# Step schedule of the shared `misc` bank and of the FFN phases retimed, with the `xT` evacuation moved from VectorE to ScalarE

A Trainium2 kernel in raw Bass, reviewed for correctness before it was run.

## The reference

~~~python
import numpy as np
import jax
import jax.numpy as jnp
def _softmax(x, axis=-1):
    return jax.nn.softmax(x, axis=axis)
def _gelu(x):
    return jax.nn.gelu(x, approximate=True)
def _silu(x):
    return jax.nn.silu(x)
def _sigmoid(x):
    return jax.nn.sigmoid(x)
def _layernorm(x, axis=-1, eps=1e-05):
    m = jnp.mean(x, axis=axis, keepdims=True)
    v = jnp.var(x, axis=axis, keepdims=True)
    return (x - m) / jnp.sqrt(v + eps)
def _scatter_add(tgt, idx, src, axis=0):
    return tgt.at[idx].add(src)
def _segment_sum(src, seg, n):
    return jax.ops.segment_sum(src, seg, n)
kernel_name = 'mk_flamingo_gated_d1_seqx_r4_5eb448'
def setup_inputs(seed: int=0):
    np.random.seed(seed)
    _w = jnp.asarray
    def _rec_inputs():
        import jax
        import jax.numpy as jnp
        _rk = jax.random.key(seed)
        x = -0.0002928 + 1 * jax.random.normal(jax.random.fold_in(_rk, 1), (16, 128, 512), jnp.float32)
        _lenS = 128 - jax.random.randint(jax.random.fold_in(_rk, 7), (16,), 0, max(1, 128 // 4) + 1, jnp.int32)
        _lenS2 = 128 - jax.random.randint(jax.random.fold_in(_rk, 8), (16,), 0, max(1, 128 // 4) + 1, jnp.int32)
        _ctx_2048P = jax.random.normal(jax.random.fold_in(_rk, 11), (16, 16, 512), jnp.float32)
        _ctx_2048c = jax.random.dirichlet(jax.random.fold_in(_rk, 511), 0.3 * jnp.ones((16,), jnp.float32), (16, 128))
        _ctx_2048t = jnp.einsum('bsk,bkd->bsd', _ctx_2048c, _ctx_2048P)
        _ctx_2048t = _ctx_2048t * jax.lax.rsqrt(jnp.mean(jnp.square(_ctx_2048t)) + 1e-12) * 0.953939
        ctx_2048 = -1.39393e-06 + 0.999914 * (_ctx_2048t + 0.3 * jax.random.normal(jax.random.fold_in(_rk, 611), (16, 128, 512), jnp.float32))
        _g = jax.random.normal(jax.random.fold_in(_rk, 9001), (2, 1), jnp.float32)
        _g = jnp.sign(_g) * jnp.maximum(jnp.abs(_g), 1.0) + (_g == 0) * 1.0
        g_xattn = _g[0]
        g_ffn = _g[1]
        return (x, ctx_2048, g_xattn, g_ffn)
    x, ctx_2048, g_xattn, g_ffn = _rec_inputs()
    def _L0_xattn_setup():
        import math
        import jax, jax.numpy as jnp
        import numpy as np
        N_HEADS = 8
        CHANNELS = 128
        K_CH = CHANNELS // N_HEADS
        THETA = 10000.0
        def _rope_freqs(length, dim):
            inv_freq = 1.0 / THETA ** (jnp.arange(0, dim, 2, dtype=jnp.float32) / dim)
            f = jnp.arange(length, dtype=jnp.float32)[:, None] * inv_freq[None, :]
            return jnp.concatenate([f, f], axis=-1)
        def _apply_rotary(pos, t):
            half = t.shape[-1] // 2
            rot = jnp.concatenate([-t[..., half:], t[..., :half]], axis=-1)
            return t * jnp.cos(pos) + rot * jnp.sin(pos)
        def _proj(inp, W, b):
            return jnp.einsum('oc,bct->bot', W, inp) + b[None, :, None]
        key = jax.random.key(seed)
        ks = jax.random.split(key, 10)
        B, C, T = (4, CHANNELS, 512)
        bound = math.sqrt(6.0 / (C + C))
        def w(k):
            return jax.random.uniform(k, (C, C), jnp.float32, -bound, bound)
        return {'x': jax.random.normal(ks[0], (B, C, T), jnp.float32), 'c': jax.random.normal(ks[1], (B, C, T), jnp.float32), 'Wq': w(ks[2]), 'bq': jnp.zeros((C,), jnp.float32), 'Wk': w(ks[3]), 'bk': jnp.zeros((C,), jnp.float32), 'Wv': w(ks[4]), 'bv': jnp.zeros((C,), jnp.float32), 'Wo': w(ks[5]), 'bo': jnp.zeros((C,), jnp.float32)}
    _L0_xattn_all = _L0_xattn_setup()
    _L0_xattn_in = {k: v for k, v in _L0_xattn_all.items() if k in ('Wq', 'bq', 'Wk', 'bk', 'Wv', 'bv', 'Wo', 'bo')}
    del _L0_xattn_all
    def _L0_ffn_setup():
        import jax, jax.numpy as jnp
        import numpy as np
        D_MODEL = 512
        D_EXPERT = 2048
        EPS = 1e-08
        def ternary_quant(w):
            scale = jnp.mean(jnp.abs(w)) + EPS
            q = jnp.clip(jnp.round(w / scale), -1.0, 1.0) * scale
            return w + jax.lax.stop_gradient(q - w)
        key = jax.random.key(seed)
        k_x, k_up, k_gate, k_down = jax.random.split(key, 4)
        std_in = 1.0 / np.sqrt(D_MODEL)
        std_exp = 1.0 / np.sqrt(D_EXPERT)
        return {'x': jax.random.normal(k_x, (4, 512, D_MODEL), dtype=jnp.float32), 'W_up': jax.random.normal(k_up, (D_EXPERT, D_MODEL), dtype=jnp.float32) * std_in, 'W_gate': jax.random.normal(k_gate, (D_EXPERT, D_MODEL), dtype=jnp.float32) * std_in, 'W_down': jax.random.normal(k_down, (D_MODEL, D_EXPERT), dtype=jnp.float32) * std_exp}
    _L0_ffn_all = _L0_ffn_setup()
    _L0_ffn_in = {k: v for k, v in _L0_ffn_all.items() if k in ('W_up', 'W_gate', 'W_down')}
    del _L0_ffn_all
    return {'x': x, 'ctx_2048': ctx_2048, 'g_xattn': g_xattn, 'g_ffn': g_ffn, 'L0_xattn_Wq': _L0_xattn_in['Wq'], 'L0_xattn_bq': _L0_xattn_in['bq'], 'L0_xattn_Wk': _L0_xattn_in['Wk'], 'L0_xattn_bk': _L0_xattn_in['bk'], 'L0_xattn_Wv': _L0_xattn_in['Wv'], 'L0_xattn_bv': _L0_xattn_in['bv'], 'L0_xattn_Wo': _L0_xattn_in['Wo'], 'L0_xattn_bo': _L0_xattn_in['bo'], 'L0_ffn_W_up': _L0_ffn_in['W_up'], 'L0_ffn_W_gate': _L0_ffn_in['W_gate'], 'L0_ffn_W_down': _L0_ffn_in['W_down']}
def reference(x, ctx_2048, g_xattn, g_ffn, L0_xattn_Wq, L0_xattn_bq, L0_xattn_Wk, L0_xattn_bk, L0_xattn_Wv, L0_xattn_bv, L0_xattn_Wo, L0_xattn_bo, L0_ffn_W_up, L0_ffn_W_gate, L0_ffn_W_down):
    import jax
    import jax.numpy as jnp
    def _L0_xattn_ref(x, c, Wq, bq, Wk, bk, Wv, bv, Wo, bo):
        import math
        import jax, jax.numpy as jnp
        import numpy as np
        N_HEADS = 8
        CHANNELS = 128
        K_CH = CHANNELS // N_HEADS
        THETA = 10000.0
        def _rope_freqs(length, dim):
            inv_freq = 1.0 / THETA ** (jnp.arange(0, dim, 2, dtype=jnp.float32) / dim)
            f = jnp.arange(length, dtype=jnp.float32)[:, None] * inv_freq[None, :]
            return jnp.concatenate([f, f], axis=-1)
        def _apply_rotary(pos, t):
            half = t.shape[-1] // 2
            rot = jnp.concatenate([-t[..., half:], t[..., :half]], axis=-1)
            return t * jnp.cos(pos) + rot * jnp.sin(pos)
        def _proj(inp, W, b):
            return jnp.einsum('oc,bct->bot', W, inp) + b[None, :, None]
        b, _, t_t = x.shape
        t_s = c.shape[2]
        q_emb = _rope_freqs(t_t, K_CH)
        k_emb = _rope_freqs(t_s, K_CH)
        def split_heads(t):
            return t.reshape(b, N_HEADS, K_CH, t.shape[2]).transpose(0, 1, 3, 2)
        q = split_heads(_proj(x, Wq, bq))
        k = split_heads(_proj(c, Wk, bk))
        v = split_heads(_proj(c, Wv, bv))
        q = _apply_rotary(q_emb, q)
        k = _apply_rotary(k_emb, k)
        scores = jnp.einsum('bhtc,bhsc->bhts', q, k) / math.sqrt(K_CH)
        p_attn = jax.nn.softmax(scores, axis=-1)
        out = jnp.einsum('bhts,bhsc->bhtc', p_attn, v)
        out = out.transpose(0, 1, 3, 2).reshape(b, N_HEADS * K_CH, t_t)
        return _proj(out, Wo, bo)
    def _L0_ffn_ref(x, W_up, W_gate, W_down):
        import jax, jax.numpy as jnp
        import numpy as np
        D_MODEL = 512
        D_EXPERT = 2048
        EPS = 1e-08
        def ternary_quant(w):
            scale = jnp.mean(jnp.abs(w)) + EPS
            q = jnp.clip(jnp.round(w / scale), -1.0, 1.0) * scale
            return w + jax.lax.stop_gradient(q - w)
        wu = ternary_quant(W_up)
        wg = ternary_quant(W_gate)
        wd = ternary_quant(W_down)
        up = jnp.einsum('bsd,ed->bse', x, wu)
        gate = jnp.einsum('bsd,ed->bse', x, wg)
        hidden = jax.nn.silu(up) * gate
        return jnp.einsum('bse,de->bsd', hidden, wd)
    x = x + jnp.tanh(g_xattn[0]) * _L0_xattn_ref(_layernorm(x, axis=-1), ctx_2048, L0_xattn_Wq, L0_xattn_bq, L0_xattn_Wk, L0_xattn_bk, L0_xattn_Wv, L0_xattn_bv, L0_xattn_Wo, L0_xattn_bo)
    x = x + jnp.tanh(g_ffn[0]) * _L0_ffn_ref(_layernorm(x, axis=-1), L0_ffn_W_up, L0_ffn_W_gate, L0_ffn_W_down)
    return x
_drawn_inputs = setup_inputs
def setup_inputs(seed=0):
    import zlib
    import numpy as np
    out = dict(_drawn_inputs(seed))
    spreads = {'L0_xattn_bq': (0.0, 0.431),
     'L0_xattn_bk': (0.0, 0.8),
     'L0_xattn_bv': (0.0, 0.1),
     'L0_xattn_bo': (0.0, 0.1)}
    factors = {}
    for name, (base, spread) in spreads.items():
        noise = np.random.default_rng([zlib.crc32(name.encode()), seed]).standard_normal(out[name].shape)
        drawn = base * np.exp(spread * noise) if base else spread * noise
        out[name] = jnp.asarray(drawn.astype(out[name].dtype))
    for name, factor in factors.items():
        out[name] = (out[name] * factor).astype(out[name].dtype)
    return out
~~~

## The kernel before

This version passed the check below.

Parts that the change does not touch are left out, as marked.

~~~python
import numpy as np
import concourse.bass as bass
from concourse import mybir
from contextlib import ExitStack
BATCH, CH, SEQ = 16, 128, 512
HEADS = 8
HD = CH // HEADS
EXPERT = 2048
P = 128
TT = SEQ // P
ET = EXPERT // P
GROUP = HEADS // 2
PAIR = 2
PAIRS = BATCH // PAIR
TILES = HEADS * TT
QUADS = TILES // GROUP
QK_SCALE = 16.0
SHIFT = QK_SCALE * QK_SCALE
XN_SCALE = 2048.0
HID_SCALE = 16.0
LAG = 6
SMALL = 5 * CH + 5
MAGIC = 1.5 * 2.0 ** 23
SHIFT_ROW = 96
LN_EPS = 1e-5
TERNARY_EPS = 1e-8
S_OT1, S_OBACK, S_ROW1, S_WO = 4, 7, 8, 9
S_QPROJ, S_KPROJ, S_VPROJ, S_XT0, S_XT1, S_OT0, S_ROW0 = 11, 13, 15, 17, 19, 22, 24
W_ABS_AT = ((-2, 16), (-1, 17), (0, 28))
W_SUM_AT = ((-2, 21), (-1, 21), (1, 1))
W_SCALE_AT = ((-2, 22), (-1, 22), (1, 2))
W_ROUND_AT = ((-2, 24), (-1, 24), (1, 4))
W_QUANT_AT = ((-1, 6), (0, 8), (1, 16))
S_FFN = 20
def flamingo_block(nc, x, ctxt, attn_weights, rotary, wupT, wgateT, wdownT, out):
    f32, f16 = mybir.dt.float32, mybir.dt.float16
    ALU, ACT, AX = mybir.AluOpType, mybir.ActivationFunctionType, mybir.AxisListType
    ctx = ExitStack()
    with ctx:
        def sb(name, shape, dt=f32):
            return ctx.enter_context(nc.sbuf_tensor(name, shape, dt))
        def sem(name):
            return ctx.enter_context(nc.semaphore(name))
        arena = sb("arena", [P, 16384])
        stage_a = arena[:, 0:8192]
        stage_b = arena[:, 8192:16384]
        w_up = sb("w_up", [P, TT, EXPERT], f16)
        w_gate = sb("w_gate", [P, TT, EXPERT], f16)
        w_down = arena[:, 12288:16384].bitcast(f16).rearrange("p (t d) -> p t d", t=ET)
        hid = arena[:, 0:4096].bitcast(f16).rearrange("p (e l r) -> p e l r", e=ET, l=2)
        x1_res = arena[:, 4096:5120].rearrange("p (b t) -> p b t", b=PAIR)
        y_out = arena[:, 5120:6144].rearrange("p (b t) -> p b t", b=PAIR)
        xT = arena[:, 6144:7168].bitcast(f16).rearrange("p (t l r) -> p t l r", t=TT, l=2)
        th = arena[:, 7168:7680].rearrange("p (b r) -> p b r", b=2)
        hu = arena[:, 7680:7936]
# ... lines 56 to 65 left out
        q_hl, k_hl = sb("q_hl", [P, 2, SEQ], f16), sb("k_hl", [P, 2, SEQ], f16)
        v_sb = [sb(f"v_sb{i}", [P, TT, HEADS, 2 * HD]) for i in range(2)]
        o_raw = sb("o_raw", [P, 2, SEQ])
        o_tok = sb("o_tok", [P, TT, CH])
        o_ch = sb("o_ch", [P, SEQ])
        attn = sb("attn", [P, SEQ])
# ... lines 72 to 97 left out
        q_scr = nc.dram_tensor("q_scr", [2, P, SEQ], f16, kind="Internal").ap()
        k_scr = nc.dram_tensor("k_scr", [2, P, SEQ], f16, kind="Internal").ap()
        def bank(name):
            return ctx.enter_context(nc.psum_tensor(name, [P, 512], f32))
# ... lines 102 to 105 left out
        ff_ps = [bank("ff_ps0"), bank("ff_ps1")]
        misc16 = misc[:, :].bitcast(f16)
        consts_set, ident_set = sem("consts_set"), sem("ident_set")
        small_loaded, tables_loaded, dve_small = sem("small_loaded"), sem("tables_loaded"), sem("dve_small")
# ... lines 110 to 113 left out
        abs_done, wsum_ready, wscale_done, winv_done = (sem(n) for n in ("abs_done", "wsum_ready", "wscale_done", "winv_done"))
        rounded, clipped_above, quant_done = sem("rounded"), sem("clipped_above"), sem("quant_done")
        xin_loaded = [sem("xin_loaded0"), sem("xin_loaded1")]
        cin_loaded = [sem("cin_loaded0"), sem("cin_loaded1")]
# ... lines 118 to 125 left out
        st_loaded = [sem("st_loaded0"), sem("st_loaded1")]
        mx_ready, mx_done, max16_done, maxT_ready, max_row_done = (sem(n) for n in ("mx_ready", "mx_done", "max16_done", "maxT_ready", "max_row_done"))
        row_loaded = [sem("row_loaded0"), sem("row_loaded1")]
        st_ready, exp_done, pv_done, o_copied = (sem(n) for n in ("st_ready", "exp_done", "pv_done", "o_copied"))
        oT_ready, rec_done, o_tok_done, ob_ready, o_ch_done = (sem(n) for n in ("oT_ready", "rec_done", "o_tok_done", "ob_ready", "o_ch_done"))
        wo_ready, attn_done, x1_done = sem("wo_ready"), sem("attn_done"), sem("x1_done")
        bn2_done, mv2_done, rstd2_step, xn2_done, xhi_done, xlo_done = (sem(n) for n in ("bn2_done", "mv2_done", "rstd2_step", "xn2_done", "xhi_done", "xlo_done"))
        xT_ready, xT_done = sem("xT_ready"), sem("xT_done")
        ug_ready, tanh_done, hu_done, hb_done, hhi_done, hlo_done = (sem(n) for n in ("ug_ready", "tanh_done", "hu_done", "hb_done", "hhi_done", "hlo_done"))
        x1_moved, y_ready, y_done = sem("x1_moved"), sem("y_ready"), sem("y_done")
        out_written = [sem("out_written0"), sem("out_written1")]
# ... lines 137 to 145 left out
        def carry_wait(eng):
            eng.sem_inc(passed, 1)
        def exists(b, count=BATCH):
            return not isinstance(b, int) or 0 <= b < count
        def is_at(b, n):
            return isinstance(b, int) and b == n
        def pairs(eng, iteration, last=PAIRS - 2):
            for p in (-1, 0, 1):
                for e in range(PAIR):
                    iteration(p, e)
            with eng.Fori(2, last + 1) as p:
                for e in range(PAIR):
                    iteration(p, e)
            for p in range(last + 1, PAIRS + 2):
                for e in range(PAIR):
                    iteration(p, e)
        def up_gate_span(S):
            n = 6 * (S - S_FFN)
            return range(max(n, 0), max(min(n + 6, 16 * ET), 0))
        def ffn_tile_at(S):
            done = [n // 16 for n in up_gate_span(S) if n % 16 == 15]
            return done[0] if done else None
        @block.tensor
        def _(pe):
            MM, TR = nc.tensor.matmul, nc.tensor.transpose
# ... lines 171 to 176 left out
            def iteration(p, e):
                b = PAIR * p + e
                for s in range(TILES):
                    S = TILES * e + s
                    if exists(b):
# ... lines 182 to 187 left out
                        MM(st_ps[s % 2][:, :], k_st[e][0:SHIFT_ROW + 1, h, P * j:P * j + P], q_st[e][0:SHIFT_ROW + 1, h, :],
                           start=True, stop=True).then_inc(st_ready, 1)
                    mb, m = (b, s + TILES - LAG) if s < LAG else (b + 1, s - LAG)
                    me = e if s < LAG else 1 - e
                    if exists(mb):
                        if m == 0 and (is_at(mb, 0) or is_at(mb, 1)):
                            pe.wait_ge(consts_set, 6)
                            pe.wait_ge(rows_zero, 4)
                        if m == 0:
                            wait(pe, st_loaded[me], 128 * (p + 2 if e else p + 1))
                        h, j = m // TT, m % TT
                        wait(pe, mx_done, TILES * mb + m - 1)
                        MM(mx_ps[m % 2][:, :], q_st[me][0:SHIFT_ROW, h, P * j:P * j + P],
                           k_st[me][0:SHIFT_ROW, h, :], start=True, stop=True).then_inc(mx_ready, 1)
                    if exists(p - 1, PAIRS):
                        for n in up_gate_span(S):
                            t, r = n // 16, n % 16
                            if n == 0:
                                wait(pe, xT_done, 2 * p)
                                if is_at(p, 1):
                                    pe.wait_ge(quant_done, 24)
                            if n == 0:
                                wait(pe, y_done, 2 * (p - 1) - 1)
                            if n == 16:
                                wait(pe, y_done, 2 * (p - 1))
                            if r == 0:
                                wait(pe, hb_done, ET * (p - 1) + t - 1)
                            w, c = (w_up, 0) if r < 8 else (w_gate, 256)
                            k, hl = (r % 8) // 2, r % 2
                            mm = MM(ff_ps[t % 2][:, c:c + 256], w[:, k, P * t:P * t + P], xT[:, k, hl, :],
                                    start=(r % 8 == 0), stop=(r % 8 == 7))
                            if r == 15:
                                mm.then_inc(ug_ready, 1)
                    if exists(p - 2, PAIRS) and S < 16:
                        for n in range(4 * S, 4 * S + 4):
                            i, t, hl = n // 32, (n % 32) // 2, n % 2
                            if n % 32 == 0:
                                wait(pe, hb_done, ET * (p - 1))
                            if i == 0 and hl == 0:
                                wait(pe, hlo_done, ET * (p - 2) + t + 1)
                            mm = MM(ff_ps[i][:, :], hid[:, t, hl, P * i:P * i + P], w_down[:, t, :],
                                    start=(n % 32 == 0), stop=(n % 32 == 31))
                        if n % 32 == 31:
                            mm.then_inc(y_ready, 1)
                    qb_, k = (b, (s - 5) // 4) if s >= 5 else (b - 1, QUADS - 1)
                    if s % 4 == 1 and exists(qb_):
                        ve = e if s >= 5 else 1 - e
                        g, j = k // 4, k % 4
                        wait(pe, exp_done, TILES * qb_ + 4 * k + 4)
                        if k == 0:
                            wait(pe, v_done, qb_ + 1)
                            if is_at(qb_, 0):
                                pe.wait_ge(v_ones, 2)
                        if k % 4 == 0:
                            wait(pe, o_copied, 2 * qb_ + g)
                        for a in range(GROUP):
                            mm = MM(pv_ps[32 * a:32 * a + 32, :], v_sb[ve][:, j, GROUP * g + a, :],
                                    probs[:, (4 * k + a) % 8, :], start=(j == 0), stop=(j == TT - 1))
                        mm.then_inc(pv_done, 1)
                    if (s == S_OT1 and exists(b - 1)) or (s == S_OT0 and exists(b)):
                        ob, g = (b - 1, 1) if s == S_OT1 else (b, 0)
                        wait(pe, o_copied, 2 * ob + g + 1)
                        if g:
                            wait(pe, o_tok_done, 2 * ob + g)
                            wait(pe, max_row_done, 2 * (ob + 1) + 1, 2 * BATCH)
                        else:
                            wait(pe, v_done, b + 2, BATCH)
                            wait(pe, attn_done, b)
                            if e == 0:
                                wait(pe, xT_done, 2 * p)
                        for j in range(TT):
                            mm = TR(misc[:, P * j:P * j + P], o_raw[:, g, P * j:P * j + P], ident[:, :])
                        mm.then_inc(oT_ready, 1)
                    if s == S_OBACK and exists(b - 1):
                        wait(pe, o_tok_done, 2 * b)
                        for j in range(TT):
                            mm = TR(misc[:, P * j:P * j + P], o_tok[:, j, :], ident[:, :])
                        mm.then_inc(ob_ready, 1)
                    if (s == S_ROW1 and exists(b)) or (s == S_ROW0 and exists(b + 1)):
                        rb, half = (b, 1) if s == S_ROW1 else (b + 1, 0)
                        wait(pe, max16_done, 2 * rb + half + 1)
                        if half:
                            wait(pe, o_ch_done, b)
                            wait(pe, max_row_done, 2 * b + 1)
                        else:
                            wait(pe, o_tok_done, 2 * b + 1)
                            wait(pe, v_done, b + 2, BATCH)
                        TR(misc16[0:16, 0:P], max16[:, 16 * half:16 * half + 16], ident16[:, :]).then_inc(maxT_ready, 1)
                    if s == S_WO and exists(b - 1):
                        wait(pe, o_ch_done, b)
                        wait(pe, max_row_done, 2 * b + 2, 2 * BATCH)
                        MM(misc[:, :], wo_sb, o_ch[:, :], start=True, stop=True).then_inc(wo_ready, 1)
                    if s == S_QPROJ and exists(b + 2):
                        if is_at(b, -2):
                            pe.wait_ge(small_loaded, 16)
                        wait(pe, xn_done, b + 3)
                        wait(pe, attn_done, b)
                        wait(pe, max_row_done, 2 * b + 2, 2 * BATCH)
                        MM(misc[:, :], wq_sb, xin[e][:, :], start=True, stop=True).then_inc(q_ready, 1)
                    if s == S_KPROJ and exists(b + 2):
                        wait(pe, cin_loaded[e], 16 * (p + 2))
                        wait(pe, qb_done, b + 3)
                        MM(misc[:, :], wk_sb, cin[e][:, :], start=True, stop=True).then_inc(k_ready, 1)
                    if s == S_VPROJ and exists(b + 1):
                        wait(pe, kb_done, b + 3, BATCH)
                        wait(pe, attn_done, b)
                        wait(pe, max_row_done, 2 * b + 2, 2 * BATCH)
                        for j in range(TT):
                            mm = MM(misc[:, P * j:P * j + P], cin[1 - e][:, P * j:P * j + P], wv_sb,
                                    start=True, stop=True)
                        mm.then_inc(v_ready, 1)
                    if e == 0 and s in (S_XT0, S_XT1) and exists(p - 1, PAIRS):
                        i = 0 if s == S_XT0 else 1
                        wait(pe, xlo_done, 2 * (p - 1) + i + 1)
                        wait(pe, v_done, b + 2, BATCH)
                        wait(pe, attn_done, b)
                        if i:
                            wait(pe, xT_done, 2 * (p - 1) + 1)
                        for k in range(TT):
                            for hl in range(2):
                                c = P * (2 * k + hl)
                                mm = TR(misc16[:, c:c + P], x_hl[i][:, hl, P * k:P * k + P], ident16[:, :])
                        mm.then_inc(xT_ready, 1)
                    for m, at in enumerate(W_SUM_AT):
                        if isinstance(b, int) and (b, s) == at:
# ... lines 313 to 315 left out
        def _(act):
            def load_weights(m, src):
                stage = stage_b if m == 1 else stage_a
                for c in range(4):
                    act.dma_start(stage[:, 2048 * c:2048 * c + 2048], src[:, 2048 * c:2048 * c + 2048]).then_inc(w_loaded[m][c], 16)
            act.wait_ge(small_loaded, 16)
            nc.scalar.activation(tgate[:, :], gates, ACT.Tanh).then_inc(gate_tanh, 1)
            act.wait_ge(cin_loaded[0], 16)
            load_weights(0, wupT)
            load_weights(1, wgateT)
            def quarter(m, c):
                stage = stage_b if m == 1 else stage_a
                return stage[:, 2048 * c:2048 * c + 2048]
            def ternary_quarter(m, c):
# ... lines 330 to 332 left out
            def abs_rows(m, c):
                act.wait_ge(w_loaded[m][c], 16)
                if m == 2:
                    act.wait_ge(quant_done, 16)
                nc.scalar.activation(ternary_quarter(m, c), quarter(m, c), ACT.Abs,
                                     accum_out=asum[:, m, c:c + 1]).then_inc(abs_done, 1)
            def round_quarter(m, c):
                act.wait_ge(winv_done, m + 1)
                act.wait_ge(abs_done, 4 * m + c + 1)
                nc.scalar.activation(quarter(m, c), quarter(m, c), ACT.Identity, bias=magic[:, :],
                                     scale=winv[:, m:m + 1]).then_inc(rounded, 1)
            def iteration(p, e):
                b = PAIR * p + e
                for s in range(TILES):
                    S = TILES * e + s
                    if exists(b):
                        wait(act, st_ready, TILES * b + s + 1)
                        if s % 4 == 0:
                            wait(act, pv_done, QUADS * b + s // 4 - 1)
                        nc.scalar.activation(probs[:, s % 8, :], st_ps[s % 2][:, :], ACT.Exp,
                                             scale=1.0 / (SHIFT * float(HD) ** 0.5)).then_inc(exp_done, 1)
                    if (s == 2 and exists(b - 1)) or (s == 18 and exists(b)):
                        ob, g = (b - 1, 1) if s == 2 else (b, 0)
                        wait(act, pv_done, QUADS * ob + 4 * g + 4)
                        wait(act, oT_ready, 2 * (ob - 1) + g + 1)
                        nc.scalar.activation(o_raw[:, g, :], pv_ps[:, :], ACT.Copy).then_inc(o_copied, 1)
                    if s == S_OBACK + 1 and exists(b - 1):
                        wait(act, ob_ready, b)
                        wait(act, wo_ready, b - 1)
                        nc.scalar.activation(o_ch[:, :], misc[:, :], ACT.Copy).then_inc(o_ch_done, 1)
                    if s == S_WO + 1 and exists(b - 1):
                        wait(act, wo_ready, b)
                        wait(act, x1_done, b - 1)
                        nc.scalar.activation(attn[:, :], misc[:, :], ACT.Identity, bias=tbo[:, :],
                                             scale=tgate[:, 0:1]).then_inc(attn_done, 1)
                    if s == S_QPROJ + 1 and exists(b + 2):
                        wait(act, q_ready, b + 3)
                        wait(act, qlo_done, b + 2)
                        if is_at(b, -2):
                            act.wait_ge(dve_small, 1)
                        nc.scalar.activation(qb[:, :], misc[:, :], ACT.Identity, bias=bq16[:, :],
                                             scale=QK_SCALE).then_inc(qb_done, 1)
                    if s == S_KPROJ + 1 and exists(b + 2):
                        wait(act, k_ready, b + 3)
                        wait(act, klo_done, b + 2)
                        nc.scalar.activation(kb[:, :], misc[:, :], ACT.Identity, bias=bk16[:, :],
                                             scale=QK_SCALE).then_inc(kb_done, 1)
                    t = ffn_tile_at(S - 1)
                    if t is not None and exists(p - 1, PAIRS):
                        wait(act, ug_ready, ET * (p - 1) + t + 1)
                        wait(act, hu_done, ET * (p - 1) + t - 1)
                        nc.scalar.activation(th[:, t % 2, :], ff_ps[t % 2][:, 0:256], ACT.Tanh,
                                             scale=up_half[:, :]).then_inc(tanh_done, 1)
                    for m in range(3):
                        for c in range(4):
                            if not isinstance(b, int):
                                continue
                            if (b, s - c) == W_ABS_AT[m]:
                                abs_rows(m, c)
                            if (b, s - c) == W_ROUND_AT[m]:
                                round_quarter(m, c)
                    if is_at(b, -1) and s == 16:
                        act.wait_ge(quant_done, 8)
                        load_weights(2, wdownT)
            pairs(act, iteration)
        @block.vector
        def _(dve):
            V = nc.vector
# ... lines 401 to 416 left out
            def quantise(m, c):
                src = [stage_a, stage_b, stage_a][m][:, 1024 * c:1024 * c + 1024]
                if m < 2:
                    dst = [w_up, w_gate][m][:, c // 2, 1024 * (c % 2):1024 * (c % 2) + 1024]
                else:
                    dst = w_down[:, 2 * c:2 * c + 2, :].rearrange("p t d -> p (t d)")
                dve.wait_ge(rounded, 4 * m + c // 2 + 1)
                V.tensor_scalar(dst, src, MAGIC + 1.0, MAGIC, ALU.min, ALU.subtract).then_inc(clipped_above, 1)
                dve.wait_ge(clipped_above, 8 * m + c + 1)
                V.tensor_scalar(dst, dst, -1.0, None, ALU.max).then_inc(quant_done, 1)
            def ffn_constants():
                V.tensor_scalar(up_half[:, :], wscale[:, 0:1], 0.5 / XN_SCALE, None, ALU.mult)
# ... lines 429 to 436 left out
            def iteration(p, e):
                b = PAIR * p + e
                for s in range(TILES):
                    S = TILES * e + s
                    mb, m = (b, s + TILES - LAG) if s < LAG else (b + 1, s - LAG)
                    if exists(mb):
                        wait(dve, mx_ready, TILES * mb + m + 1)
# ... lines 444 to 446 left out
                    if (s == LAG - 1 and exists(b)) or (s == LAG + 15 and exists(b + 1)):
                        rb, half = (b, 1) if s == LAG - 1 else (b + 1, 0)
                        wait(dve, mx_done, TILES * rb + 16 * half + 16)
                        wait(dve, maxT_ready, 2 * rb + half - 1)
                        V.tensor_scalar(max16[:, 16 * half:16 * half + 16], maxima[:, 16 * half:16 * half + 16],
                                        1.0 / SHIFT, None, ALU.mult).then_inc(max16_done, 1)
                    if (s == S_ROW1 + 1 and exists(b)) or (s == S_ROW0 + 1 and exists(b + 1)):
                        rb, half = (b, 1) if s == S_ROW1 + 1 else (b + 1, 0)
                        wait(dve, maxT_ready, 2 * rb + half + 1)
                        wait(dve, row_loaded[half], 16 * rb)
                        V.tensor_copy(max_row[half][:, :], misc16[0:16, 0:P]).then_inc(max_row_done, 1)
                    if s == 1 and exists(b + 2):
                        wait(dve, xin_loaded[e], 16 * (p + 2))
# ... lines 460 to 464 left out
                    if s == 4 and exists(b + 2):
                        wait(dve, rstd1_done, b + 3)
                        V.tensor_scalar(xin[e][:, :], xin[e][:, :], mv1[:, 0:1], rstd1[:, :], ALU.subtract,
                                        ALU.mult).then_inc(xn_done, 1)
                    if (s == S_OT1 + 1 and exists(b - 1)) or (s == S_OT0 + 1 and exists(b)):
                        ob, g = (b - 1, 1) if s == S_OT1 + 1 else (b, 0)
                        wait(dve, oT_ready, 2 * ob + g + 1)
                        wait(dve, o_tok_done, 2 * (ob - 1) + g + 1)
                        V.reciprocal(rec[:, g, :], misc[:, HD::2 * HD]).then_inc(rec_done, 1)
                        wait(dve, rec_done, 2 * ob + g + 1)
                        wait(dve, ob_ready, ob)
                        sums = misc[:, :].rearrange("p (t j c) -> p t j c", t=TT, c=2 * HD)[:, :, :, 0:HD]
                        V.tensor_tensor(o_tok[:, :, 64 * g:64 * g + 64].rearrange("p t (j c) -> p t j c", c=HD), sums,
                                        rec[:, g, :].rearrange("p (t j) -> p t j", t=TT).unsqueeze(3)
                                        .to_broadcast([P, TT, GROUP, HD]), ALU.mult).then_inc(o_tok_done, 1)
                    if s == S_WO + 2 and exists(b - 1):
                        wait(dve, attn_done, b)
                        wait(dve, xres_loaded[1 - e], 16 * (p + 1 if e else p))
                        wait(dve, x1_moved, 16 * (p if e else p - 1), 16 * PAIRS)
                        V.tensor_tensor(x1[:, 1 - e, :], attn[:, :], xres[1 - e][:, :], ALU.add).then_inc(x1_done, 1)
                        wait(dve, x1_done, b)
# ... lines 486 to 489 left out
                        V.bn_aggr(mv2[:, :], stats2[:, :]).then_inc(mv2_done, 1)
                    if s == S_WO + 4 and exists(b - 1):
                        wait(dve, rstd2_step, 3 * b)
                        wait(dve, xlo_done, b - 1)
                        V.tensor_scalar(xn2[:, :], x1[:, 1 - e, :], mv2[:, 0:1], rstd2s[:, :], ALU.subtract,
                                        ALU.mult).then_inc(xn2_done, 1)
                        wait(dve, xn2_done, b)
                        wait(dve, xT_ready, b - 2)
                        V.tensor_copy(x_hl[1 - e][:, 0, :], xn2[:, :]).then_inc(xhi_done, 1)
                    if s == S_QPROJ + 2 and exists(b + 2):
                        wait(dve, qb_done, b + 3)
                        wait(dve, rope_q, 3 * (b + 2))
                        carry_wait(dve)
                        V.stream_shuffle(rq[:, :], qb[:, :], swap).then_inc(rq_done, 1)
                    if s == S_KPROJ + 2 and exists(b + 2):
                        wait(dve, kb_done, b + 3)
                        wait(dve, rope_k, 3 * (b + 2))
                        carry_wait(dve)
                        V.stream_shuffle(rk[:, :], kb[:, :], swap).then_inc(rk_done, 1)
                    if s == S_VPROJ + 1 and exists(b + 1):
                        wait(dve, v_ready, b + 2)
                        wait(dve, pv_done, QUADS * b)
                        V.tensor_tensor(v_sb[1 - e][:, :, :, 0:HD],
                                        misc[:, :].rearrange("p (t h c) -> p t h c", t=TT, c=HD),
                                        bv_sb.rearrange("p (h c) -> p h c", c=HD).unsqueeze(1)
                                        .to_broadcast([P, TT, HEADS, HD]), ALU.add).then_inc(v_done, 1)
                    if s == 18 and exists(b + 2):
                        wait(dve, rope_q, 3 * (b + 3))
                        wait(dve, scr_written, 32 * (b + 2))
                        V.tensor_copy(q_hl[:, 0, :], qb[:, :]).then_inc(qhi_done, 1)
                    if s == 21 and exists(b + 2):
                        wait(dve, rope_k, 3 * (b + 3))
                        V.tensor_copy(k_hl[:, 0, :], kb[:, :]).then_inc(khi_done, 1)
                    if e == 0 and s in (S_XT0 + 1, S_XT1 + 1) and exists(p - 1, PAIRS):
                        i = 0 if s == S_XT0 + 1 else 1
                        wait(dve, xT_ready, 2 * (p - 1) + i + 1)
                        wait(dve, ug_ready, ET * (p - 1))
                        if is_at(p, 1):
                            dve.wait_ge(quant_done, 24)
                        V.tensor_copy(xT[:, :, :, P * i:P * i + P],
                                      misc16.rearrange("p (t l r) -> p t l r", t=TT, l=2)).then_inc(xT_done, 1)
                    t = ffn_tile_at(S - 1)
                    if t is not None and exists(p - 1, PAIRS):
                        n = ET * (p - 1) + t
                        wait(dve, tanh_done, n + 1)
                        wait(dve, hb_done, n)
                        V.scalar_tensor_tensor(out=hu, in0=th[:, t % 2, :], scalar=1.0,
                                               in1=ff_ps[t % 2][:, 0:256], op0=ALU.add, op1=ALU.mult).then_inc(hu_done, 1)
                        wait(dve, hu_done, n + 1)
                        wait(dve, hlo_done, n - 1)
                        V.scalar_tensor_tensor(out=hb[:, t % 2, :], in0=hu, scalar=1.0 / (XN_SCALE * XN_SCALE * HID_SCALE),
                                               in1=ff_ps[t % 2][:, 256:512], op0=ALU.mult, op1=ALU.mult).then_inc(hb_done, 1)
                        wait(dve, hb_done, n + 1)
                        if t == 0:
                            wait(dve, y_ready, 2 * (p - 1))
                        V.tensor_copy(hid[:, t, 0, :], hb[:, t % 2, :]).then_inc(hhi_done, 1)
                    if e == 0 and s in (9, 17) and exists(p - 2, PAIRS):
                        i = 0 if s == 9 else 1
                        wait(dve, y_ready, 2 * (p - 2) + i + 1)
                        wait(dve, x1_moved, 16 * (p - 1))
                        wait(dve, out_written[i], 16 * (p - 1))
                        V.scalar_tensor_tensor(out=y_out[:, i, :], in0=ff_ps[i][:, :], scalar=y_coef[:, :],
                                               in1=x1_res[:, i, :], op0=ALU.mult, op1=ALU.add).then_inc(y_done, 1)
                    for m in range(3):
                        if not isinstance(b, int):
                            continue
                        if (b, s) == W_SCALE_AT[m]:
                            weight_scale(m)
                            if m == 2:
                                ffn_constants()
                        at, first = W_QUANT_AT[m]
                        if b == at and first <= s < first + 8:
                            quantise(m, s - first)
            pairs(dve, iteration)
        @block.gpsimd
        def _(pool):
            G = nc.gpsimd
            G.memset(half_neg[:, :], -0.5).then_inc(consts_set, 1)
            G.memset(ones[:, :], 1.0).then_inc(consts_set, 1)
# ... lines 569 to 580 left out
            def iteration(p, e):
                b = PAIR * p + e
                for s in range(TILES):
                    S = TILES * e + s
                    if s == 1 and exists(b + 2):
# ... lines 586 to 591 left out
                        G.tensor_tensor(rstd1[:, :], ve1[:, :], half_neg[:, :], ALU.pow).then_inc(rstd1_done, 1)
                    if s == S_WO + 3 and exists(b - 1):
                        wait(pool, mv2_done, b)
                        carry_wait(pool)
# ... lines 596 to 601 left out
                        G.tensor_scalar(rstd2s[:, :], rstd2[:, :], XN_SCALE, None, ALU.mult).then_inc(rstd2_step, 1)
                    if s == S_WO + 5 and exists(b - 1):
                        wait(pool, xhi_done, b)
                        G.tensor_tensor(x_hl[1 - e][:, 1, :], xn2[:, :], x_hl[1 - e][:, 0, :],
                                        ALU.subtract).then_inc(xlo_done, 1)
                    for s0, src, turned, turned_done, steps in ((15, qb, rq, rq_done, rope_q), (18, kb, rk, rk_done, rope_k)):
                        if s == s0 and exists(b + 2):
                            wait(pool, turned_done, b + 3)
                            if is_at(b, -2):
                                pool.wait_ge(tables_loaded, 16)
                            G.tensor_tensor(src[:, :], src[:, :], cos_sb, ALU.mult).then_inc(steps, 1)
# ... lines 613 to 623 left out
                    t = ffn_tile_at(S - 1)
                    if t is not None and exists(p - 1, PAIRS):
                        wait(pool, hhi_done, ET * (p - 1) + t + 1)
                        G.tensor_tensor(hid[:, t, 1, :], hb[:, t % 2, :], hid[:, t, 0, :],
                                        ALU.subtract).then_inc(hlo_done, 1)
            pairs(pool, iteration)
        @block.sync
        def _(sp):
# ... lines 632 to 650 left out
            def iteration(p, e):
# ... lines 652 to 664 left out
                if exists(b):
                    wait(sp, max_row_done, 2 * b + 2)
                    wait(sp, st_ready, TILES * (b - 1))
                    sp.dma_start(q_st[e][SHIFT_ROW:SHIFT_ROW + 1, GROUP:HEADS, :].rearrange("p h (a t) -> p (h a) t", a=TT),
# ... lines 669 to 675 left out
                if e == 0 and exists(p - 1, PAIRS):
                    wait(sp, x1_done, 2 * p)
                    wait(sp, y_done, 2 * (p - 1))
                    if is_at(p, 1):
                        sp.wait_ge(quant_done, 24)
                    sp.dma_start(x1_res, x1[:, :, :]).then_inc(x1_moved, 16)
                if exists(b + 1):
                    wait(sp, max_row_done, 2 * (b + 1) + 1)
                    sp.dma_start(q_st[1 - e][SHIFT_ROW:SHIFT_ROW + 1, 0:GROUP, :].rearrange("p h (a t) -> p (h a) t", a=TT),
                                 max_row[0][:, :]).then_inc(row_loaded[0], 16)
                if exists(b + 2):
                    wait(sp, st_loaded[1 - e], 128 * (p + 2 if e else p + 1))
                    wait(sp, qlo_done, b + 3)
                    sp.dma_start(q_scr.rearrange("l p t -> p l t"), q_hl[:, :, :]).then_inc(scr_written, 16)
# ... lines 690 to 701 left out
            for i in range(PAIR):
                sp.wait_ge(out_written[i], 16 * (PAIRS + 1))
def _tables():
    inv = (np.float32(1.0) / np.float32(10000.0) ** (np.arange(0, HD, 2, dtype=np.float32) / np.float32(HD))).astype(np.float32)
# ... lines 706 to 708 left out
    cos = np.tile(np.cos(f).T, (HEADS, 1)).astype(np.float32)
    sin = np.tile((np.sin(f) * sign[None, :]).T, (HEADS, 1)).astype(np.float32)
    return np.ascontiguousarray(np.stack([cos, sin], axis=1))
def kernel(x, ctx_2048, g_xattn, g_ffn, L0_xattn_Wq, L0_xattn_bq, L0_xattn_Wk, L0_xattn_bk, L0_xattn_Wv,
# ... lines 713 to 731 left out
    for name, v in ins.items():
        v = np.ascontiguousarray(v)
        arrays[f"in_{name}"] = v
        args.append(nc.dram_tensor(f"in_{name}", v.shape, mybir.dt.from_np(v.dtype), kind="ExternalInput").ap())
    out = nc.dram_tensor("out_0", (BATCH, CH, SEQ), mybir.dt.float32, kind="ExternalOutput").ap()
# ... lines 737 to 740 left out
~~~

## The change

The change pulls the attention output chain (OT1, OBACK, WO) earlier in each batch and puts the WO projection ahead of the second shift-row transpose. It moves the two `xT` PSUM copies from VectorE to ScalarE to relieve VectorE. The up/gate matmuls start at step 22 and the down projection at step 2, so each has slack behind its producers. The down projection's bank wait is split per `ff_ps` bank, so the first half need not wait for the last up/gate tile before it starts.

~~~diff
--- before.py
+++ after.py
@@ -23,16 +23,17 @@
 MAGIC = 1.5 * 2.0 ** 23
 SHIFT_ROW = 96
 LN_EPS = 1e-5
 TERNARY_EPS = 1e-8
-S_OT1, S_OBACK, S_ROW1, S_WO = 4, 7, 8, 9
-S_QPROJ, S_KPROJ, S_VPROJ, S_XT0, S_XT1, S_OT0, S_ROW0 = 11, 13, 15, 17, 19, 22, 24
+S_OT1, S_OBACK, S_WO, S_ROW1 = 3, 5, 7, 8
+S_QPROJ, S_KPROJ, S_VPROJ, S_XT0, S_XT1, S_OT0, S_ROW0 = 11, 13, 15, 17, 19, 22, 25
 W_ABS_AT = ((-2, 16), (-1, 17), (0, 28))
 W_SUM_AT = ((-2, 21), (-1, 21), (1, 1))
 W_SCALE_AT = ((-2, 22), (-1, 22), (1, 2))
 W_ROUND_AT = ((-2, 24), (-1, 24), (1, 4))
 W_QUANT_AT = ((-1, 6), (0, 8), (1, 16))
-S_FFN = 20
+S_DOWN = 2
+S_FFN = 22
 def flamingo_block(nc, x, ctxt, attn_weights, rotary, wupT, wgateT, wdownT, out):
     f32, f16 = mybir.dt.float32, mybir.dt.float16
     ALU, ACT, AX = mybir.AluOpType, mybir.ActivationFunctionType, mybir.AxisListType
     ctx = ExitStack()
@@ -217,13 +218,13 @@
                             mm = MM(ff_ps[t % 2][:, c:c + 256], w[:, k, P * t:P * t + P], xT[:, k, hl, :],
                                     start=(r % 8 == 0), stop=(r % 8 == 7))
                             if r == 15:
                                 mm.then_inc(ug_ready, 1)
-                    if exists(p - 2, PAIRS) and S < 16:
-                        for n in range(4 * S, 4 * S + 4):
+                    if exists(p - 2, PAIRS) and S_DOWN <= S < S_DOWN + 16:
+                        for n in range(4 * (S - S_DOWN), 4 * (S - S_DOWN) + 4):
                             i, t, hl = n // 32, (n % 32) // 2, n % 2
                             if n % 32 == 0:
-                                wait(pe, hb_done, ET * (p - 1))
+                                wait(pe, hb_done, ET * (p - 1) - 1 + i)
                             if i == 0 and hl == 0:
                                 wait(pe, hlo_done, ET * (p - 2) + t + 1)
                             mm = MM(ff_ps[i][:, :], hid[:, t, hl, P * i:P * i + P], w_down[:, t, :],
                                     start=(n % 32 == 0), stop=(n % 32 == 31))
@@ -266,17 +267,16 @@
                     if (s == S_ROW1 and exists(b)) or (s == S_ROW0 and exists(b + 1)):
                         rb, half = (b, 1) if s == S_ROW1 else (b + 1, 0)
                         wait(pe, max16_done, 2 * rb + half + 1)
                         if half:
-                            wait(pe, o_ch_done, b)
+                            wait(pe, attn_done, b)
                             wait(pe, max_row_done, 2 * b + 1)
                         else:
                             wait(pe, o_tok_done, 2 * b + 1)
                             wait(pe, v_done, b + 2, BATCH)
                         TR(misc16[0:16, 0:P], max16[:, 16 * half:16 * half + 16], ident16[:, :]).then_inc(maxT_ready, 1)
                     if s == S_WO and exists(b - 1):
                         wait(pe, o_ch_done, b)
-                        wait(pe, max_row_done, 2 * b + 2, 2 * BATCH)
                         MM(misc[:, :], wo_sb, o_ch[:, :], start=True, stop=True).then_inc(wo_ready, 1)
                     if s == S_QPROJ and exists(b + 2):
                         if is_at(b, -2):
                             pe.wait_ge(small_loaded, 16)
@@ -364,8 +364,17 @@
                         wait(act, wo_ready, b)
                         wait(act, x1_done, b - 1)
                         nc.scalar.activation(attn[:, :], misc[:, :], ACT.Identity, bias=tbo[:, :],
                                              scale=tgate[:, 0:1]).then_inc(attn_done, 1)
+                    if e == 0 and s in (S_XT0 + 1, S_XT1 + 1) and exists(p - 1, PAIRS):
+                        i = 0 if s == S_XT0 + 1 else 1
+                        wait(act, xT_ready, 2 * (p - 1) + i + 1)
+                        wait(act, ug_ready, ET * (p - 1))
+                        if is_at(p, 1):
+                            act.wait_ge(quant_done, 24)
+                        nc.scalar.activation(xT[:, :, :, P * i:P * i + P],
+                                             misc16.rearrange("p (t l r) -> p t l r", t=TT, l=2),
+                                             ACT.Copy).then_inc(xT_done, 1)
                     if s == S_QPROJ + 1 and exists(b + 2):
                         wait(act, q_ready, b + 3)
                         wait(act, qlo_done, b + 2)
                         if is_at(b, -2):
@@ -519,16 +528,8 @@
                         V.tensor_copy(q_hl[:, 0, :], qb[:, :]).then_inc(qhi_done, 1)
                     if s == 21 and exists(b + 2):
                         wait(dve, rope_k, 3 * (b + 3))
                         V.tensor_copy(k_hl[:, 0, :], kb[:, :]).then_inc(khi_done, 1)
-                    if e == 0 and s in (S_XT0 + 1, S_XT1 + 1) and exists(p - 1, PAIRS):
-                        i = 0 if s == S_XT0 + 1 else 1
-                        wait(dve, xT_ready, 2 * (p - 1) + i + 1)
-                        wait(dve, ug_ready, ET * (p - 1))
-                        if is_at(p, 1):
-                            dve.wait_ge(quant_done, 24)
-                        V.tensor_copy(xT[:, :, :, P * i:P * i + P],
-                                      misc16.rearrange("p (t l r) -> p t l r", t=TT, l=2)).then_inc(xT_done, 1)
                     t = ffn_tile_at(S - 1)
                     if t is not None and exists(p - 1, PAIRS):
                         n = ET * (p - 1) + t
                         wait(dve, tanh_done, n + 1)
@@ -542,10 +543,10 @@
                         wait(dve, hb_done, n + 1)
                         if t == 0:
                             wait(dve, y_ready, 2 * (p - 1))
                         V.tensor_copy(hid[:, t, 0, :], hb[:, t % 2, :]).then_inc(hhi_done, 1)
-                    if e == 0 and s in (9, 17) and exists(p - 2, PAIRS):
-                        i = 0 if s == 9 else 1
+                    if e == 0 and s in (S_DOWN + 8, S_DOWN + 16) and exists(p - 2, PAIRS):
+                        i = 0 if s == S_DOWN + 8 else 1
                         wait(dve, y_ready, 2 * (p - 2) + i + 1)
                         wait(dve, x1_moved, 16 * (p - 1))
                         wait(dve, out_written[i], 16 * (p - 1))
                         V.scalar_tensor_tensor(out=y_out[:, i, :], in0=ff_ps[i][:, :], scalar=y_coef[:, :],
~~~

## The check

The check is the build for the chip, then a run in the instruction-level simulator with its race detector on. The run must end, and the outputs must be finite and agree with the reference within bounds. The ways it can end:

A. it passes
B. a data race: two accesses to the same memory (SBUF, PSUM or DRAM) that nothing orders, a PSUM bank conflict among them
C. a semaphore race: a wait that different increments can meet, or an increment or clear that is not ordered with a wait and can change what the wait sees
D. deadlock or hang: instructions wait on each other for ever, whether the build finds the cycle, the simulator stops, or the run times out
E. NaN or inf turns up in an output or on the way
F. wrong values: finite, but they differ from the reference by more than the check allows
G. a read of memory that was never written or still holds another tile's data, or an access out of bounds
H. the build refuses the kernel: no space, an operand or instruction that the hardware rules do not allow, or a check of the builder such as low-precision accumulation
I. the chip stops the program with an error

## The review, before the run

**`misc` bank, new order OT1(3), OBACK(5), WO(7), ROW1(8), QPROJ(11).**
- OT1 waits for `o_tok_done` 2b-1 and `max_row_done` 2b+1, so the OT0 and ROW0 readers have finished.
- OBACK waits for `o_tok_done` 2b, which follows both VectorE reads.
- WO waits for `o_ch_done` b, the ScalarE read of OBACK. ROW1 now comes later, so dropping its `max_row_done` wait is sound.
- ROW1 waits for `attn_done` b, the reader of WO. ScalarE gives it at step 8, after an exp whose score matmul precedes ROW1 in PE's step 8, so there is no cycle.
- QPROJ keeps both waits. ROW0 at 25 waits for `o_tok_done` 2b+1. Safe.

**`xT` copy on ScalarE.**
- XT1 waits for `xT_done` 2(p-1)+1, and OT0 waits for `xT_done` 2p, so `misc` is not overwritten early.
- The write to `xT` waits for `ug_ready` ET*(p-1), and at p=1 for `quant_done` 24, which protects the arena overlap.
- The fp16 read of PSUM is legal on ScalarE: the Trainium skill's "PSUM — Partial Sum Buffer" allows reads of any dtype. The output goes to SBUF, and its shape matches (4, 2, 128).

**`attn`, `o_ch`, `x1`, `x_hl`.** All their waits are batch counts, independent of the step numbers: `x1_done` b-1, `wo_ready` b-1, `x1_moved`, `xT_ready` b-2. The earlier steps keep the producer order. Safe.

**Down projection.**
- `S_DOWN <= S < S_DOWN + 16` gives n = 0..63.
- `y_ready` rises at S=9 and S=17, and VectorE reads at 10 and 18. This matches.
- `hb_done` at `ET * (p - 1) - 1 + i` covers tile 14 for `ff_ps[0]` and tile 15 for `ff_ps[1]`, so the bank reuse is ordered.

**Up/gate trip count.** This is the place that deserves the least trust.
- `TILES` = 8*4 = 32 and `PAIR` = 2, so `S = TILES * e + s` runs 0..63.
- `up_gate_span` issues six matmuls a step from `S_FFN`, out of 16*ET = 256. That takes 43 steps.
- With `S_FFN = 20` the last step is S=62 (n=252..255), and tile 15 is consumed at S=63 through `ffn_tile_at(S - 1)`. It fits exactly.
- With `S_FFN = 22` the last steps are S=63 with n = 6*41 = 246..251, and then S=64 with n=252..255. S=64 does not exist. Nothing carries the remainder into the next pair, because each pair computes `up_gate_span(S)` afresh and S=0 and S=1 give empty ranges.

Matmuls 252..255 of every pair are therefore never issued. `if r == 15: mm.then_inc(ug_ready, 1)` needs n=255 for tile 15, so `ug_ready` reaches 15 for the first pair instead of 16. `ffn_tile_at` never returns 15, so `tanh_done`, `hu_done`, `hb_done`, `hhi_done` and `hlo_done` also stop at 15.

**Consequence at p=2, e=0.**
- The down projection starts at S=2: `hb_done` needs 16-1+0 = 15, which holds.
- At S=9, n=30 gives i=0, t=15, hl=0, and PE executes `wait(pe, hlo_done, ET * (p - 2) + t + 1)`, which needs 16. The count is 15.
- The next `hlo_done` increment can only come from p=2's own up/gate work at S>=22, later in PE's own stream. PE waits for ever.
- ScalarE then starves on `st_ready` and VectorE on `mx_ready`. ScalarE's `ug_ready` wait of 16 at XT0+1 could not be met either.

**Anything earlier?** Through p=1 every bank hand-off is ordered as above. Tile 15's half-finished accumulation in `ff_ps[1]` is not read before the stall. A refusal by the builder looks unlikely, since the same operand patterns built for VectorE. Some lines are left out, among them the weight-sum matmul, but its step is unchanged.

A: 2%
B: 2%
C: 1%
D: 92%
E: 0.5%
F: 1%
G: 0.5%
H: 1%
I: 0%

Forecast: D

## The result

The version deadlocked.

~~~text
DeadlockException: Deadlock detected!
simulate(): machine quiescent with 30 timeline(s) still parked — deadlock:
  core 0 I-1506: parked on DeviceAcquire { device: Engine { engine: PE, component: WAIT_STAGE }, role: OTHER, parts: DeviceParts { mask: 65535, mode: 0 } }
  core 0 I-1506: parked on SemWait { wait: SyncWait { sync_type: semaphore, id: 187, ant_name: Some("hlo_done"), wait_mode: sem_ge_reg, wait_value: None, wait_reg: Some("PE_tmp_1503") }, receive_overhead_ns: 29 }
  core 0 I-1507: parked on DeviceAcquire { device: Engine { engine: PE, component: WAIT_STAGE }, role: OTHER, parts: DeviceParts { mask: 65535, mode: 0 } }
  core 0 I-1509: parked on DeviceAcquire { device: Engine { engine: PE, component: WAIT_STAGE }, role: OTHER, parts: DeviceParts { mask: 65535, mode: 0 } }
  core 0 I-1510: parked on DeviceAcquire { device: Engine { engine: PE, component: WAIT_STAGE }, role: OTHER, parts: DeviceParts { mask: 65535, mode: 0 } }
  core 0 I-1511: parked on DeviceAcquire { device: Engine { engine: PE, component: WAIT_STAGE }, role: OTHER, parts: DeviceParts { mask: 65535, mode: 0 } }
  core 0 I-1512: parked on DeviceAcquire { device: Engine { engine: PE, component: WAIT_STAGE }, role: OTHER, parts: DeviceParts { mask: 65535, mode: 0 } }
  core 0 I-1514: parked on DeviceAcquire { device: Engine { engine: PE, component: WAIT_STAGE }, role: OTHER, parts: DeviceParts { mask: 65535, mode: 0 } }
  core 0 I-4181: parked on SemWait { wait: SyncWait { sync_type: semaphore, id: 162, ant_name: Some("st_ready"), wait_mode: sem_ge_reg, wait_value: None, wait_reg: Some("Activation_tmp_4178") }, receive_overhead_ns: 8 }
  core 0 I-4183: parked on DeviceAcquire { device: Engine { engine: Activation, component: WAIT_STAGE }, role: OTHER, parts: DeviceParts { mask: 65535, mode: 0 } }
  core 0 I-5806: parked on SemWait { wait: SyncWait { sync_type: semaphore, id: 155, ant_name: Some("mx_ready"), wait_mode: sem_ge_reg, wait_value: None, wait_reg: Some("DVE_tmp_5803") }, receive_overhead_ns: 7 }
  core 0 I-7021: parked on SemWait { wait: SyncWait { sync_type: semaphore, id: 178, ant_name: Some("xhi_done"), wait_mode: sem_ge_reg, wait_value: None, wait_reg: Some("Pool_tmp_6990") }, receive_overhead_ns: 35 }
  core 0 I-7023: parked on DeviceAcquire { device: Engine { engine: Pool, component: WAIT_STAGE }, role: OTHER, parts: DeviceParts { mask: 65535, mode: 0 } }
  core 0 I-7024: parked on DeviceAcquire { device: Engine { engine: Pool, component: WAIT_STAGE }, role: OTHER, parts: DeviceParts { mask: 65535, mode: 0 } }
[cut]
~~~

## The repair

A later version passed the same check. Against the failing version:

~~~diff
--- before.py
+++ after.py
@@ -155,20 +155,20 @@
                 for e in range(PAIR):
                     iteration(p, e)
             with eng.Fori(2, last + 1) as p:
                 for e in range(PAIR):
                     iteration(p, e)
             for p in range(last + 1, PAIRS + 2):
                 for e in range(PAIR):
                     iteration(p, e)
         def up_gate_span(S):
-            n = 6 * (S - S_FFN)
-            return range(max(n, 0), max(min(n + 6, 16 * ET), 0))
+            n = [min(max(16 * ET * k // (2 * TILES - 1 - S_FFN), 0), 16 * ET) for k in (S - S_FFN, S - S_FFN + 1)]
+            return range(*n)
         def ffn_tile_at(S):
             done = [n // 16 for n in up_gate_span(S) if n % 16 == 15]
             return done[0] if done else None
         @block.tensor
         def _(pe):
             MM, TR = nc.tensor.matmul, nc.tensor.transpose
             def weight_sum(m):
                 pe.wait_ge(consts_set, 2)
                 pe.wait_ge(abs_done, 4 * (m + 1))
~~~

## Why

**The fault.** The change moves the start of the up/gate matmuls with `S_FFN = 22` (it was 20). It leaves their fixed rate of six per step in `n = 6 * (S - S_FFN)`.

A pair needs `16 * ET` = 256 of these matmuls. `TILES` is 8 * 4 = 32 and `PAIR` is 2, so `S = TILES * e + s` covers 0 to 63. Steps 22 to 63 are 42 steps, which hold 252 matmuls. The span at S=63 is 246 to 251, and 252 to 255 would belong to S=64, which does not exist. Each pair computes its spans afresh, so nothing carries the remainder over. With `S_FFN = 20` the last matmuls fell at S=62, and S=63 was left for the consumers.

**The missing increment.** Tile 15 is complete only at n=255, where `mm.then_inc(ug_ready, 1)` runs. That matmul is never emitted, and `ffn_tile_at` never returns 15. ScalarE, VectorE and GpSimd therefore emit no work for that tile either. After the first pair's FFN, in trip p=1, `hlo_done` has 15 increments instead of 16.

**The stall.** The down projection for that pair runs in trip p=2. At S=9 it issues n = 28 to 31. At n=30, t is 15 and `wait(pe, hlo_done, ET * (p - 2) + t + 1)` asks for 16.

In code order this wait sits at S=9 of p=2. The next up/gate matmul, whose chain could raise `hlo_done` again, sits later in the same PE stream, at S=22. PE waits on an increment that only code behind the wait could start.

The message shows PE parked on `hlo_done` with `sem_ge_reg`, which fits the `Fori` loop that begins at p=2. The other engines follow:
- PE has issued its step-9 score and max matmuls, so ScalarE parks on `st_ready` and VectorE on `mx_ready` at step 10.
- In that iteration VectorE does not reach `S_WO + 4` = 11, so GpSimd parks on `xhi_done` at `S_WO + 5` = 12.

**The repair.** It rewrites only `up_gate_span`. The boundary is now `16 * ET * k // (2 * TILES - 1 - S_FFN)`, which is 256 * k // 41, clamped to 0 and 256. S=22 covers 0 to 5. S=62 covers 249 to 255. S=63 is empty.

Each step issues six or seven matmuls, so no step finishes two tiles. All 256 are issued by S=62, and `ffn_tile_at(S - 1)` retires tile 15 at S=63. This cures the cause, because the work now fits the window that `S_FFN = 22` leaves.

The `- 1` in the divisor matters. By count, a schedule whose last matmul fell at S=63 would complete tile 15 on PE, but its consumers would never be emitted (not run).

The rest of the change is untouched by the repair and passes with it: the new order on `misc`, the dropped `max_row_done` wait, the ScalarE copy of `xT`, `S_DOWN`, and the split `hb_done` wait. None of these caused the failure.

**Not settled.** The message gives neither the value waited for nor the trip. The 16, the 15, n=30 and the steps at which the engines park come from counting the code. Part of the listing, including the body of `wait`, is not printed.

## On a chip

It would hang on a chip as well, because the instructions that should raise `hlo_done` to 16 are not in the program, and no timing can supply them. This rests on the code and on the Trainium skill's "Debugging Trainium Hangs", which lists unsatisfiable semaphore waits as a cause of hangs that end in a timeout.

## The review in hindsight

The review was right, and it named the wait on which the simulator found PE parked. The deciding step was to count the capacity of the window instead of only checking the new start: "With `S_FFN = 22` the last steps are S=63 with n = 6*41 = 246..251, and then S=64 with n=252..255. S=64 does not exist."

It then followed the lost n=255 through `ug_ready` and the consumers to a count of 15. It found the first wait needing 16, at p=2, S=9, n=30, and showed that the next possible increment lies later in PE's own stream. Its prediction that ScalarE would starve on `st_ready` and VectorE on `mx_ready` matches the message.

Its clearance of the `misc` order, the `xT` move and the `hb_done` split is supported by the repair, which leaves all of them in place and passes. It did not name GpSimd's wait on `xhi_done`, which is only a further consequence.

## What to carry to other kernels

When the start of a phase moves in a fixed-length step schedule, multiply the remaining steps by the rate and compare the product with the total work. Leave room as well for consumers that run a step later, as `ffn_tile_at(S - 1)` does here. A span function that clamps its range at the total does not show that the last step reaches the total; deriving the rate from the window, as the repair does, keeps the two tied, but check then that no step finishes more tiles than `ffn_tile_at` hands on, which is one. Where work falls off the end, the stall can appear a trip later, at the first wait that needs the missing count.
